# A change to a kernel

A Trainium2 kernel in raw Bass. Each change is traced through the code before it is run; then its result is given, and at the end why.

## The inputs

From the reference program:

~~~python
kernel_name = 'mk_decoder_postln_d1_seqx_r4_6f8ad3'
~~~

The reference program's inputs, by name, type and shape:

~~~text
x: float32 [1, 2048, 256]
ctx_1024: float32 [1, 1601, 256]
mask_Bx1x1xS2_bf1: bool [1, 1, 1, 1601]
L0_attn_qkv_w: float32 [768, 256]
L0_attn_proj_w: float32 [256, 256]
L0_attn_proj_b: float32 [256]
L0_attn_slopes: float32 [16]
L0_xattn_Wq: float32 [256, 256]
L0_xattn_Wk: float32 [256, 256]
L0_xattn_Wv: float32 [256, 256]
L0_xattn_Wo: float32 [256, 256]
L0_ffn_router_w: float32 [8, 256]
L0_ffn_w1: float32 [8, 1024, 256]
L0_ffn_b1: float32 [8, 1024]
L0_ffn_w2: float32 [8, 256, 1024]
L0_ffn_b2: float32 [8, 256]
~~~

## The kernel

This version passes the check below. Parts that the changes do not touch are left out, as marked.

~~~python
from contextlib import ExitStack
import concourse.bass as bass
from concourse import mybir
import numpy as np
ALU = mybir.AluOpType
ACT = mybir.ActivationFunctionType
AX = mybir.AxisListType
F32 = mybir.dt.float32
F32R = mybir.dt.float32r
BF16 = mybir.dt.bfloat16
U8 = mybir.dt.uint8
I32 = mybir.dt.int32
P = 128
N = 2048
C = 256
# ... lines 16 to 20 left out
TT = N // P
QB = 512
NQB = N // QB
E = 8
F = 1024
FT = F // P
SB = 256
# ... lines 28 to 33 stand in the diff
S0 = 13
HL = 2
BIAS_ROWS = 4
PAIR_ROWS = 3 * D
M_ROWS = BIAS_ROWS + PAIR_ROWS
S_ROWS = M_ROWS + HL
HALF = N // 2
SUM_AT = 2
LEAD = 5
RING = 3
PRING = 12
XRING = CT * N // QB
SBANKS = 3
RSLOTS = 2
TABLE = N - P + HALF
XCH = 402
MASKED = -1.0e38
SCALE = float(D) ** -0.5
MAX_BIAS = 8.0
EPS = 1e-5
HEADS_LOOPED = 12
class Plan:
# ... lines 56 to 66 left out
        order = sorted(range(first, end), key=lambda n: n ^ swap)
# ... lines 68 to 76 left out
    def ring_items(self, b, h):
        whole = isinstance(h, int)
        items = []
        slot = b + LEAD
# ... lines 81 to 105 left out
        before = h - 1
# ... lines 107 to 112 left out
        before = h - 1
# ... lines 114 to 116 left out
SELF = Plan(TT, QB, True)
CROSS = Plan(NXP // P, XCH, False)
def layer(nc, x, xT, ctxT, mask, wqkvT, wrotT, wpT, bp, slopes, xwqT, xwkT, xwvT, xwoT, rT, w1T, b1T, w2T, b2,
          cosT, sinT, constQ, constQX, constKL, constK0, ones3, ident, identb, dist, distT, sel, pick, out):
    with ExitStack() as ctx:
        def sb(name, shape, dt=F32):
            return ctx.enter_context(nc.sbuf_tensor(name, shape, dt))
        def ps(name, shape, dt=F32):
            return ctx.enter_context(nc.psum_tensor(name, shape, dt))
        def sem(name):
            return ctx.enter_context(nc.semaphore(name))
        X = sb("X", [P, TT, C])
# ... lines 129 to 135 stand in the diff
        idf = sb("idf", [P, P])
        ATT = sb("ATT", [P, 2, CT, P])
# ... lines 138 to 140 left out
        G = sb("G", [P, TT, E])
        top = sb("top", [P, TT, 1])
        persistent, sb = sb, lambda name, shape, dt=F32: attention_memory.enter_context(nc.sbuf_tensor(name, shape, dt))
# ... lines 144 to 149 left out
        QO = oper[:, 0:RING * HALF].rearrange("p (r n) -> p r n", r=RING)
# ... lines 151 to 156 left out
        PT = [flatXT[:, i * QB:(i + 1) * QB] for i in range(XRING)] + [late[:, i, :] for i in range(PRING - XRING)]
        QF = late[:, 0:3, :]
        scratch = late[:, 3, :]
        VS = sb("VS", [P, RING, TT, 2 * D])
# ... lines 161 to 169 left out
        base = sb("base", [P, TABLE])
# ... lines 171 to 173 left out
        OS = sb("OS", [P, QB])
# ... lines 175 to 189 left out
        skip = [sb("skip", [P, 2 * QB], BF16)[:, :], wset[:, TABLE:TABLE + QB].bitcast(BF16)]
# ... lines 191 to 196 left out
        pickS = sb("pickS", [6 * H, 3])
        attention_memory.close()
# ... lines 199 to 214 stand in the diff
        ones = sb("ones", [P, P])
        steps = sb("steps", [P, E])
        over = sb("over", [P, E, E])
        tiles = sb("tiles", [P, E])
        ends = sb("ends", [P, 2, E])
        start = sb("start", [P, E])
# ... lines 221 to 231 stand in the diff
        R = [banks[:, (SBANKS + 2 * i) * QB:(SBANKS + 2 * i + 2) * QB] for i in range(RSLOTS)]
        OA = B[7]
        O = B[6:8]
        qD = nc.dram_tensor("qD", [HL, C, N], F32).ap()
        kD = nc.dram_tensor("kD", [HL, C, N], F32).ap()
        qxD = nc.dram_tensor("qxD", [HL, C, N], F32).ap()
# ... lines 238 to 245 stand in the diff
        s_k = sem("constants_loaded")
        s_seen = sem("biased_chunk_seen")
# ... lines 248 to 254 left out
        s_m = sem("misc_constants_loaded")
# ... lines 256 to 271 left out
        s_tr = sem("attention_transposed")
        s_att = sem("attention_transpose_saved")
        s_pj = sem("output_projected")
        s_ln = sem("norm_chain")
        s_var = sem("variance_ready")
        s_sd = sem("deviation_ready")
        s_xn = sem("stream_normed")
        s_xt = sem("stream_transposed")
        s_xts = sem("stream_transpose_saved")
        s_log = sem("logits_ready")
        s_gl = sem("logits_saved")
# ... lines 283 to 312 stand in the diff
                self.loaded = [sem(f"{name}_operands_loaded{i}") for i in range(RING)]
# ... lines 314 to 326 left out
                self.cols = sem(f"{name}_shift_cols_ready")
# ... lines 328 to 344 left out
        def _(sp):
# ... lines 346 to 350 left out
            sp.dma_start(CX[:, :, 0:NX], ctxT.rearrange("(k p) n -> p k n", p=P)).then_inc(s_c, 16)
# ... lines 352 to 358 stand in the diff
                for n, (kind, half, c0, w) in enumerate(items):
# ... lines 360 to 372 left out
            sp.dma_start(X[:, :, :], x.rearrange("(t p) c -> p t c", p=P)).then_inc(s_m, 16)
            def attention_loads(A, plan, qsrc, ksrc):
                alibi = A is SA
                QF32, KF32 = QO.bitcast(F32), KO.bitcast(F32)
                def load(h, c):
                    head = bass.ds(h * D, D)
                    ld = A.loaded[c]
                    for g in range(2):
                        q = QF32[64 * g + BIAS_ROWS:64 * g + M_ROWS, c, :]
                        k = KF32[64 * g + BIAS_ROWS:64 * g + M_ROWS, c, 0:plan.nk * P]
                        cols = slice(g * HALF, (g + 1) * HALF)
                        sp.dma_start(q[0:2 * D, :], qsrc[0:2, head, cols]).then_inc(ld, 16)
                        sp.dma_start(q[2 * D:3 * D, :], qsrc[0, head, cols]).then_inc(ld, 16)
                        sp.dma_start(k[0:2 * D, :], ksrc[0:1, head, :].to_broadcast([2, D, plan.nk * P])).then_inc(ld, 16)
                        sp.dma_start(k[2 * D:3 * D, :], ksrc[1, head, :]).then_inc(ld, 16)
                        if alibi:
                            sp.dma_start(KF32[64 * g + 1:64 * g + BIAS_ROWS:2, c, :],
                                         slD[bass.ds(h * 6, 6), :][0:4:2, :]).then_inc(ld, 16)
                def place_shift(h, c):
                    if alibi:
                        sp.wait_ge(A.freed, plan.max_end(h))
                        for g in range(2):
                            cols = slice(g * HALF, (g + 1) * HALF)
                            q = QF32[64 * g:64 * g + BIAS_ROWS, c, :]
                            sp.dma_start(q[0:BIAS_ROWS:2, :], slD[bass.ds(h * 6, 6), cols][0:4:2, :]).then_inc(A.shift_loaded, 16)
                            sp.dma_start(q[1:BIAS_ROWS:2, :], negD[:, cols].to_broadcast([2, HALF])).then_inc(A.shift_loaded, 16)
# ... lines 399 to 432 left out
                    sp.dma_start(KO.bitcast(F32)[64 * g:64 * g + 1, r, 0:NXP], mRow.bitcast(F32)).then_inc(s_mrow, 16)
# ... lines 434 to 443 stand in the diff
                e = sp.value_load(own[0:1, i:i + 1], min_val=0, max_val=E - 1)
                if i >= 2:
                    sp.wait_ge(s_hid, (i - 1) * PB)
                sp.dma_start(W1[:, b, :, :], w1T[bass.ds(e * C, C), :].rearrange("(k p) f -> p k f", p=P)).then_inc(s_w1[b], 16)
# ... lines 448 to 472 stand in the diff
        def _(pool):
            pool.dma_start(slB[:, :], slopes.partition_broadcast(P)).then_inc(s_k, 16)
            pool.dma_start(slRow[:, 0:1],
                           slopes.rearrange("(h s o) -> h s o", s=1, o=1).to_broadcast([H, 6, 1])).then_inc(s_k, 16)
            pool.dma_start(mU8[:, :], mask).then_inc(s_k, 16)
            for dst, src in ((idf, ident), (idb, identb), (dTS, distT), (pickS, pick)):
                pool.dma_start(dst[:, :], src).then_inc(s_k, 16)
            pool.iota(posS, pattern=[[1, N]], base=0, channel_multiplier=0, allow_small_or_imprecise_dtypes=True).then_inc(s_rows, 1)
            pool.wait_ge(s_rows, 1)
            pool.iota(negS, pattern=[[-1, N]], base=0, channel_multiplier=0, allow_small_or_imprecise_dtypes=True).then_inc(s_rows, 1)
# ... lines 483 to 488 left out
            pool.iota(base[:, :], pattern=[[1, TABLE]], base=P - N, channel_multiplier=-1,
                      allow_small_or_imprecise_dtypes=True).then_inc(s_base, 1)
            pool.wait_ge(s_base, 1)
            pool.tensor_scalar(base[:, :], base[:, :], 0.0, None, ALU.min).then_inc(s_base, 1)
            pool.wait_ge(s_base, 2)
            def clear(r):
                pool.tensor_scalar(QO[:, r, :], base[:, 0:HALF], 0.0, None, ALU.mult)
                pool.tensor_scalar(KO[:, r, :], base[:, 0:N], 0.0, 1.0, ALU.mult, ALU.add).then_inc(s_clear, 1)
            for r in range(RING):
                clear(r)
            def attention(A, plan, V):
# ... lines 500 to 502 left out
                def stage(h, c):
                    if alibi:
                        pool.tensor_tensor(DB[:, c, :], dTS[:, :], sl8[:, bass.ds(h, 1)].to_broadcast([P, P]), ALU.mult)
                    pool.tensor_copy(VS[:, c, 0:nk, 0:D], V[:, 0:nk, bass.ds(h * D, D)]).then_inc(A.v, 1)
                def table(h, c, piece):
                    lo, hi = cuts[piece], cuts[piece + 1]
                    dst = table0 if isinstance(h, int) and h == 0 else tables[c]
                    pool.tensor_tensor(dst[:, lo:hi], base[:, lo:hi], sl8[:, bass.ds(h, 1)].to_broadcast([P, hi - lo]),
                                       ALU.mult).then_inc(A.table, 1)
# ... lines 512 to 540 left out
                if alibi:
# ... lines 542 to 550 left out
                        pool.wait_ge(s_st[i], 16 * (NPREP // 3))
                    for h in range(1, RING):
# ... lines 553 to 559 stand in the diff
                else:
                    for h in range(RING):
# ... lines 562 to 567 left out
            for r in range(RING):
                for g in range(2):
                    pool.tensor_scalar(QO[64 * g:64 * g + 1, r, :], base[64 * g:64 * g + 1, 0:HALF], 0.0, 1.0,
                                       ALU.mult, ALU.add).then_inc(s_qone, 1)
                    pool.wait_ge(s_qone, 2 * r + g + 1)
# ... lines 573 to 578 stand in the diff
            pool.iota(count[:, :], pattern=[[1, NTILES]], base=0, channel_multiplier=0,
                      allow_small_or_imprecise_dtypes=True).then_inc(s_aux, 1)
# ... lines 581 to 600 stand in the diff
                for n, (kind, half, c0, w) in enumerate(items):
                    i = first + n
# ... lines 603 to 606 left out
                    for k in range(CT):
                        mm = pe.matmul(B[2 * (i % 2)][:, 0:w], wt[:, k, off + half * P:off + (half + 1) * P],
                                       src[:, k, c0:c0 + w], start=(k == 0), stop=(k == CT - 1))
                    if kind in "qk":
                        for k in range(CT):
                            mm = pe.matmul(B[2 * (i % 2) + 1][:, 0:w], wrot[:, k, off + half * P:off + (half + 1) * P],
                                           src[:, k, c0:c0 + w], start=(k == 0), stop=(k == CT - 1))
                    mm.then_inc(s_prep, 1)
            def v_proj(src, wt, off, n, first):
                for t in range(n):
# ... lines 617 to 619 left out
                    for k in range(CT):
                        mm = pe.matmul(B[4 + i % 2][:, 0:C], src[:, k, t * P:(t + 1) * P], wt[:, k, off:off + C],
                                       start=(k == 0), stop=(k == CT - 1))
                    mm.then_inc(s_v, 1)
# ... lines 624 to 631 left out
            def attention(A, plan):
                alibi = A is SA
                nk, ch = plan.nk, plan.chunk
                def ring_item(item, pos, bank, h, c):
                    kind, a, b, ahead, edge = item
                    slot = R[bank % RSLOTS]
                    if not isinstance(pos, int) or pos >= RSLOTS:
                        pe.wait_ge(A.freed, pos + (1 - RSLOTS))
                    if kind == "max":
# ... lines 641 to 645 left out
                        for n in range(2):
                            k0 = (2 * b + n) * ch
                            mm = pe.matmul(slot[:, n * QB:n * QB + ch], QO[64 * g:64 * g + M_ROWS, c2, col:col + P],
# ... lines 649 to 655 left out
                    else:
                        pe.wait_ge(A.saved, h + (1 + ahead))
                        for t in range(4):
                            mm = pe.transpose(slot[:, t * P:(t + 1) * P], OS[:, t * P:(t + 1) * P], idf[:, :])
# ... lines 660 to 680 left out
                def pv_batch(b, h, c):
# ... lines 682 to 684 left out
                    for n in range(4):
                        qb = plan.order(b)[n]
                        mm = pe.matmul(OA[32 * qb:32 * qb + 32, :], VS[:, c, b, :], PT[(c * plan.nu + 4 * b + n) % PRING],
# ... lines 688 to 729 left out
            def project_norm(call, A, plan, w):
                pe.wait_ge(A.freed, plan.ring_before(H) + 1)
                b0 = call * TT
                for s in range(TT + 3):
                    if s < TT:
                        if s >= 2:
                            pe.wait_ge(s_att, b0 + s - 1)
                        for k in range(CT):
                            mm = pe.transpose(B[s % 2][:, k * P:(k + 1) * P], AT[:, s, k * P:(k + 1) * P], idf[:, :])
                        mm.then_inc(s_tr, 1)
                    t = s - 1
                    if 0 <= t < TT:
                        pe.wait_ge(s_att, b0 + t + 1)
                        if t >= 2:
                            pe.wait_ge(s_xn, b0 + t - 1)
                        for k in range(CT):
                            mm = pe.matmul(B[2 + t % 2][:, 0:C], ATT[:, t % 2, k, :], w[:, k, :],
                                           start=(k == 0), stop=(k == CT - 1))
                        mm.then_inc(s_pj, 1)
                    t = s - 3
                    if 0 <= t < TT:
                        pe.wait_ge(s_xn, b0 + t + 1)
                        if t >= 2:
                            pe.wait_ge(s_xts, b0 + t - 1)
                        for k in range(CT):
                            mm = pe.transpose(O[t % 2][:, k * P:(k + 1) * P], X[:, t, k * P:(k + 1) * P], idf[:, :])
                        mm.then_inc(s_xt, 1)
# ... lines 757 to 762 left out
            pe.wait_ge(s_xn, TT)
# ... lines 764 to 770 left out
            for t in range(TT):
                for k in range(CT):
                    mm = pe.matmul(B[4][:, t * E:(t + 1) * E], XT[:, k, t * P:(t + 1) * P], rS[:, k, :],
                                   start=(k == 0), stop=(k == CT - 1), skip_group_check=True)
            mm.then_inc(s_log, 1)
            pe.wait_ge(s_aux, 4)
            pe.wait_ge(s_cnt, 1)
# ... lines 778 to 802 stand in the diff
                pe.wait_ge(s_w1[b], 32 * (i // 2 + 1))
                pe.wait_ge(s_xss, i + 1)
                for n in range(PB):
                    if i >= 1:
                        pe.wait_ge(s_gelu, (i - 1) * PB + n + 1)
                    for q in range(2):
                        f = 2 * n + q
                        for k in range(CT):
                            mm = pe.matmul(HB[n][:, q * SB:(q + 1) * SB], W1[:, b, k, f * P:(f + 1) * P], XST[:, b, k, :],
                                           start=(k == 0), stop=(k == CT - 1), skip_group_check=True)
# ... lines 813 to 823 stand in the diff
                    mm.then_inc(s_moe, 1)
            transpose_tile(0)
            for i in range(NTILES):
                first_layer(i)
                if i + 1 < NTILES:
# ... lines 829 to 831 left out
            second_layer(NTILES - 1)
        @block.scalar
        def _(act):
            def prep(items, first):
                for n, (kind, half, c0, w) in enumerate(items):
# ... lines 837 to 840 left out
                    act.activation(parts[:, i % 3, 0, 0:w], QF[:, i % 3, 0:w], ACT.Copy).then_inc(s_hi, 1)
            def v_save(V, n, first):
                for t in range(n):
                    i = first + t
                    act.wait_ge(s_v, i + 1)
                    act.activation(V[:, t, :], B[4 + i % 2][:, 0:C], ACT.Copy).then_inc(s_vs, 1)
            HB = B[0:4]
# ... lines 848 to 851 left out
            def attention(A, plan):
                def save(h):
# ... lines 854 to 856 left out
                    act.activation(OS[:, :], OA, ACT.Copy).then_inc(A.saved, 1)
# ... lines 858 to 872 left out
            def root(i):
                act.wait_ge(s_var, i + 1)
                act.activation(var[:, i % 2, 1:2], var[:, i % 2, 0:1], ACT.Sqrt).then_inc(s_sd, 1)
            def transposes(call):
                b0 = call * TT
                for s in range(TT + 3):
                    if s < TT:
                        act.wait_ge(s_tr, b0 + s + 1)
                        if s >= 2:
                            act.wait_ge(s_pj, b0 + s - 1)
                        act.activation(ATT[:, s % 2, :, :].rearrange("p k j -> p (k j)"), B[s % 2][:, 0:C],
                                       ACT.Copy).then_inc(s_att, 1)
                    if 1 <= s <= TT:
                        root(b0 + s - 1)
                    t = s - 3
                    if t >= 0:
                        act.wait_ge(s_xt, b0 + t + 1)
                        act.activation(XT[:, :, t * P:(t + 1) * P], O[t % 2][:, 0:C].rearrange("p (k j) -> p k j", k=CT),
                                       ACT.Copy).then_inc(s_xts, 1)
# ... lines 892 to 894 left out
            attention(XA, CROSS)
# ... lines 896 to 909 stand in the diff
                act.wait_ge(s_w1[b], 32 * (i // 2 + 1))
                for n in range(PB):
                    act.wait_ge(s_hid, i * PB + n + 1)
                    if i >= 2 and n == 0:
                        act.wait_ge(s_moe, (i - 1) * HB2)
                    for q in range(2):
                        f = 2 * n + q
                        ins = act.activation(HID[:, b, f, :], HB[n][:, q * SB:(q + 1) * SB], ACT.Gelu, bias=b1E[:, b, f:f + 1])
# ... lines 918 to 925 stand in the diff
            def link(ins, s):
                links[s] = links.get(s, 0) + 1
                ins.then_inc(s, 1)
                dve.wait_ge(s, links[s])
            def prep(items, first):
                n = len(items)
                for s in range(n + 1):
                    if s < n:
# ... lines 934 to 938 left out
                        if kind in "qk":
# ... lines 940 to 942 left out
                            ins = dve.tensor_tensor(T2[:, i % 2, 0:w], B[2 * (i % 2) + 1][:, 0:w], sinS[:, c0:c0 + w], ALU.mult)
                            ins.then_inc(s_prepfree, 1)
                            dve.wait_ge(s_prepfree, i + 1)
                            dve.tensor_tensor(QF[:, i % 3, 0:w], T1[:, i % 2, 0:w], T2[:, i % 2, 0:w], ALU.add).then_inc(s_q, 1)
                        else:
                            dve.tensor_scalar(QF[:, i % 3, 0:w], B[2 * (i % 2)][:, 0:w], SCALE if kind == "xq" else 1.0, None,
                                              ALU.mult).then_inc(s_prepfree, 1)
# ... lines 950 to 965 left out
            dve.tensor_scalar(slopeF, slopeF, slRow[:, 6:7], None, ALU.mult).then_inc(s_sl, 1)
# ... lines 967 to 977 left out
            def attention(A, plan):
                alibi = A is SA
                ch = plan.chunk
                def ring_item(item, pos, bank, h, c):
                    kind, a, b, ahead, edge = item
                    slot = R[bank % RSLOTS]
# ... lines 984 to 1019 left out
                def step(h, c, turn):
                    pos, bank, off = plan.ring_before(h), plan.static_before(h, c), 0
                    for b in range(plan.nb):
                        if alibi:
                            tile = S[(c * plan.nu + 4 * b) % SBANKS][:, b % 4 * P:(b % 4 + 1) * P]
                            dve.wait_ge(A.scores, plan.nu * h + (4 * b + 1))
                            dve.tensor_tensor(tile, tile, DB[:, c, :], ALU.add).then_inc(A.biased, 1)
# ... lines 1027 to 1036 left out
            def norms(call):
                for s in range(TT + 1):
                    if s < TT:
                        b = s % 2
                        y = X[:, s, :] if call < 2 else AT[:, s, :]
                        if call < 2:
                            dve.wait_ge(s_pj, call * TT + s + 1)
                            link(dve.tensor_tensor(y, B[2 + b][:, 0:C], y, ALU.add), s_ln)
                        link(dve.bn_stats(stats[:, b, :], y), s_ln)
                        link(dve.bn_aggr(agg[:, b, :], stats[:, b, :]), s_ln)
                        dve.tensor_scalar(var[:, b, 0:1], agg[:, b, 1:2], EPS, None, ALU.add).then_inc(s_var, 1)
                    if s >= 1:
                        t, b = s - 1, (s - 1) % 2
                        y = X[:, t, :] if call < 2 else AT[:, t, :]
                        dve.wait_ge(s_sd, call * TT + t + 1)
                        link(dve.reciprocal(var[:, b, 2:3], var[:, b, 1:2]), s_ln)
                        link(dve.scalar_tensor_tensor(out=var[:, b, 3:4], in0=var[:, b, 2:3], scalar=var[:, b, 2:3],
                                                      in1=var[:, b, 0:1], op0=ALU.mult, op1=ALU.mult), s_ln)
                        link(dve.tensor_scalar(var[:, b, 3:4], var[:, b, 3:4], -0.5, 1.5, ALU.mult, ALU.add), s_ln)
                        link(dve.tensor_tensor(var[:, b, 4:5], var[:, b, 2:3], var[:, b, 3:4], ALU.mult), s_ln)
                        dve.tensor_scalar(X[:, t, :], y, agg[:, b, 0:1], var[:, b, 4:5], ALU.subtract, ALU.mult).then_inc(s_xn, 1)
            attention(SA, SELF)
            dve.wait_ge(s_xb, 1)
            norms(0)
# ... lines 1061 to 1068 stand in the diff
                ins.then_inc(s_gc, 1)
                dve.wait_ge(s_gc, gc[0])
            dve.wait_ge(s_log, 1)
            dve.tensor_copy(L[:, :, :], B[4][:, 0:TT * E].rearrange("p (t e) -> p t e", e=E)).then_inc(s_gl, 1)
            dve.wait_ge(s_gl, 1)
            glink(dve.tensor_reduce(top[:, :, 0], L[:, :, :], AX.X, ALU.max))
            glink(dve.tensor_tensor(cmp_[:, :, :], L[:, :, :], top[:, :, :].to_broadcast([P, TT, E]), ALU.subtract))
            glink(dve.memset(rank[:, :, :], 0.0))
            for j in range(E):
                lj = L[:, :, j:j + 1]
                if j + 1 < E:
                    glink(dve.tensor_tensor(beat[:, :, j + 1:E], lj.to_broadcast([P, TT, E - 1 - j]), L[:, :, j + 1:E], ALU.is_ge))
# ... lines 1081 to 1090 left out
            dve.tensor_tensor(held[:, :], before[:, side, TT - 1, :], rank[:, TT - 1, :], ALU.add).then_inc(s_cnt, 1)
# ... lines 1092 to 1095 left out
            dve.tensor_tensor(G[:, :, :], G[:, :, :], top[:, :, :].to_broadcast([P, TT, E]), ALU.mult).then_inc(s_g, 1)
            dve.wait_ge(s_g, 1)
            dve.wait_ge(s_order, 1)
            dve.wait_ge(s_aux, 3)
# ... lines 1100 to 1103 left out
            glink(dve.tensor_copy(ends[:, 0, :], tiles[:, :]))
            turn = 0
            for d in (1, 2, 4):
                glink(dve.tensor_copy(ends[:, 1 - turn, 0:d], ends[:, turn, 0:d]))
                glink(dve.tensor_tensor(ends[:, 1 - turn, d:E], ends[:, turn, d:E], ends[:, turn, 0:E - d], ALU.add))
                turn = 1 - turn
            glink(dve.tensor_tensor(start[:, :], ends[:, turn, :], tiles[:, :], ALU.subtract))
            glink(dve.tensor_scalar(start[:, :], start[:, :], float(SB), 1.0, ALU.mult, ALU.add))
            glink(dve.tensor_tensor(start[:, :], B[5][:, 0:E], start[:, :], ALU.add))
            glink(dve.tensor_tensor(place[:, :, :], before[:, side, :, :], start[:, :].unsqueeze(1).to_broadcast([P, TT, E]), ALU.add))
            glink(dve.tensor_tensor(place[:, :, :], place[:, :, :], rank[:, :, :], ALU.mult))
# ... lines 1115 to 1148 stand in the diff
    pos = np.arange(N)
    inv = (np.float32(1.0) / np.float32(10000.0) ** (np.arange(0, D, 2, dtype=np.float32) / np.float32(D))).astype(np.float32)
    freqs = (pos.astype(np.float32)[:, None] * inv[None, :]).astype(np.float32)
    cos, sin = np.cos(freqs).T, np.sin(freqs).T
    root = np.float32(SCALE ** 0.5)
    cosT = np.tile(np.concatenate([cos, cos]), (P // D, 1)).astype(np.float32) * root
    sinT = np.tile(np.concatenate([-sin, sin]), (P // D, 1)).astype(np.float32) * root
    hi, lo = pos // P * P, pos % P
    q = np.zeros((S0, N), np.float32)
    kl = np.zeros((S0, N), np.float32)
# ... lines 1159 to 1205 left out
~~~

## The check

Each version is built for the chip and then run in the instruction-level simulator with its race detector on. The run must end, and the outputs must be finite and agree with the reference within bounds. A version can fail by a data race, a semaphore race, a deadlock, NaN or inf, wrong values, a read of memory that it has not written, or a refusal by the build. The simulator fills memory that was never written with NaN and refuses most reads of bytes that still belong to an earlier tile. The race detector takes semaphore waits and drains, with what follows from them, as order. Queue order serves between TensorE's matmuls and transposes, except in the row-tile case below; on another engine it does not order a compute instruction's write after an earlier compute instruction's read, whatever the distance. It also counts as data races, when nothing orders them, two engines on one PSUM bank and 32-partition quadrant, reads included; two matmuls from different row tiles of one tiling mode into one bank and quadrant; and two Pool instructions in which different Q7 cores both read or both write the same 16 partitions, the cores being counted from each operand's start partition. A wait on an engine's compute instruction covers its earlier compute instructions. Most reads of SBUF or PSUM bytes last written under another tensor's name are refused, padding included.

## Change 1, to the kernel above

~~~diff
--- before.py
+++ after.py
@@ -28,6 +28,10 @@
 HB2 = SB // P
 NTILES = 2 * N // SB + E - 1
 NSLOT = NTILES * SB
+NBLK = NSLOT // P
+ROWS = N + P
+XSLOTS = 4
+ROUND = 12582912.0
 PB = FT // 2
 PARTS = 3
 MASK_ROW = 12
@@ -129,7 +133,6 @@
         AT = sb("AT", [P, TT, C])
         XT = sb("XT", [P, CT, N])
         xwo = sb("xwo", [P, CT, C])
-        b2S = sb("b2S", [E, C])
         b1S = sb("b1S", [P, E * FT])
         b1E = sb("b1E", [P, 2, FT])
         rS = sb("rS", [P, CT, E])
@@ -199,16 +202,16 @@
         sb = persistent
         W1 = sb("W1", [P, 2, CT, F])
         W2 = sb("W2", [P, 2, FT, C])
-        XS = sb("XS", [P, 2, HB2, C])
+        XS = sb("XS", [P, XSLOTS, HB2, C])
         XST = sb("XST", [P, 2, CT, SB])
         HID = sb("HID", [P, 2, FT, SB])
+        YB = sb("YB", [P, HB2, C])
         YS = sb("YS", [P, 2, HB2, C])
-        YG = sb("YG", [P, 4, C])
+        b2E = sb("b2E", [P, 2, C])
         L = sb("L", [P, TT, E])
         rank = sb("rank", [P, TT, E])
         cmp_ = sb("cmp", [P, TT, E])
         beat = sb("beat", [P, TT, E])
-        GT = sb("GT", [E, N])
         before = sb("before", [P, 2, TT, E])
         held = sb("held", [P, E])
         lower = sb("lower", [P, P])
@@ -221,11 +224,28 @@
         place = sb("place", [P, TT, E])
         chosen = sb("chosen", [P, 2, TT])
         gate2 = sb("gate2", [P, 2, TT])
-        slot = sb("slot", [P, 2, TT], I32)
         count = sb("count", [1, NTILES])
         past = sb("past", [1, NTILES, E])
         ownF = sb("ownF", [1, NTILES])
         own = sb("own", [1, NTILES], I32)
+        blank = sb("blank", [P, C])
+        seatLo = sb("seatLo", [P, P])
+        seatHi = sb("seatHi", [P, NBLK])
+        tokens = sb("tokens", [P, TT])
+        spare = sb("spare", [P, 1])
+        hi0 = sb("hi0", [P, 2, TT])
+        hi1 = sb("hi1", [P, 2, TT])
+        hi = sb("hi", [P, 2, TT])
+        lo = sb("lo", [P, 2, TT])
+        OL = sb("OL", [P, 2 * TT, P])
+        OH = sb("OH", [P, 2 * TT, NBLK])
+        OV = sb("OV", [P, 2, 2 * TT, NBLK])
+        empty = sb("empty", [P, NBLK])
+        owner = sb("owner", [P, NBLK], I32)
+        gateS = sb("gateS", [P, NBLK])
+        statsF = sb("statsF", [P, TT, 6])
+        aggF = sb("aggF", [P, TT, 2])
+        varF = sb("varF", [P, 6, TT])
         banks = ps("banks", [P, 8 * QB])
         B = [banks[:, i * QB:(i + 1) * QB] for i in range(8)]
         S = B[0:SBANKS]
@@ -238,8 +258,8 @@
         kxD = nc.dram_tensor("kxD", [HL, C, NXP], F32).ap()
         slD = nc.dram_tensor("slD", [6 * H, N], F32).ap()
         negD = nc.dram_tensor("negD", [1, N], F32).ap()
-        xsD = nc.dram_tensor("xsD", [NSLOT, C], F32).ap()
-        ysD = nc.dram_tensor("ysD", [NSLOT, C], F32).ap()
+        xnD = nc.dram_tensor("xnD", [ROWS, C], F32).ap()
+        sumD = nc.dram_tensor("sumD", [ROWS, C], F32).ap()
         s_w = sem("weights_loaded")
         s_x = sem("stream_loaded")
         s_c = sem("context_loaded")
@@ -283,30 +303,34 @@
         s_gc = sem("gate_chain")
         s_ge = sem("gate_exp")
         s_g = sem("gates_ready")
-        s_gt = sem("gates_transposed")
-        s_gts = sem("gates_transpose_saved")
-        s_b2 = sem("bias_mix_ready")
-        s_acc0 = sem("experts_sum_started")
-        s_zslot = sem("slots_cleared")
-        s_zero2 = sem("clear_tile_ready")
         s_aux = sem("order_constants_ready")
         s_cnt = sem("held_counts_ready")
         s_order = sem("order_bases_ready")
-        s_slot = sem("slots_ready")
         s_own = sem("tile_experts_ready")
-        s_disp = sem("rows_dispatched")
         s_w1 = [sem(f"first_weights_loaded{i}") for i in range(2)]
         s_w2 = [sem(f"second_weights_loaded{i}") for i in range(2)]
-        s_xs = [sem(f"slot_rows_loaded{i}") for i in range(2)]
+        s_xs = [sem(f"slot_rows_loaded{i}") for i in range(XSLOTS)]
+        s_blank = sem("blank_rows_ready")
+        s_xnd = sem("stream_rows_stored")
+        s_hot = sem("slot_digits_spread")
+        s_own1 = sem("slot_owners_ready")
+        s_own2 = sem("slot_gates_ready")
+        s_idx = sem("owner_rows_ready")
+        s_gateS = sem("slot_gates_saved")
+        s_gtv = sem("gate_values_spread")
+        s_yrd = sem("expert_rows_read")
+        s_add = sem("expert_rows_added")
+        s_fin = [sem(f"sum_rows_loaded{i}") for i in range(TT // 4)]
+        s_varF = sem("last_variance_ready")
+        s_sdF = sem("last_deviation_ready")
+        s_nF = sem("last_scales_ready")
+        s_outn = sem("output_rows_normed")
         s_xst = sem("slot_rows_transposed")
         s_xss = sem("slot_rows_saved")
         s_hid = sem("hidden_ready")
         s_gelu = sem("gelu_done")
         s_moe = sem("expert_rows_ready")
         s_ysv = sem("expert_rows_saved")
-        s_yst = [sem(f"expert_rows_stored{i}") for i in range(2)]
-        s_yg = [sem(f"expert_rows_gathered{i}") for i in range(4)]
-        s_mix = sem("expert_rows_added")
         s_out = sem("output_stored")
         class Att:
             def __init__(self, name):
@@ -352,7 +376,6 @@
             for w, src in ((xwk, xwkT), (xwv, xwvT), (xwq, xwqT), (wp, wpT), (xwo, xwoT)):
                 sp.dma_start(w[:, :, :], src.rearrange("(k p) n -> p k n", p=P)).then_inc(s_c, 16)
             sp.dma_start(bpS[:, :], bp.partition_broadcast(P)).then_inc(s_m, 16)
-            sp.dma_start(b2S[:, :], b2).then_inc(s_m, 16)
             sp.dma_start(b1S[:, :], b1T).then_inc(s_m, 16)
             sp.dma_start(rS[:, :, :], rT.rearrange("(k p) n -> p k n", p=P)).then_inc(s_m, 16)
             def store_parts(items, first):
@@ -434,10 +457,13 @@
             store_parts(PREP2, NPREP)
             stored(NPREP + len(PREP2))
             attention_loads(XA, CROSS, qxD, kxD)
-            sp.wait_ge(s_tr, TT + 1)
-            sp.wait_ge(s_zero2, 1)
-            sp.dma_start(xsD.rearrange("(p s) c -> p s c", p=P),
-                         YG[:, 0:1, :].to_broadcast([P, NSLOT // P, C])).then_inc(s_zslot, 16)
+            sp.wait_ge(s_blank, 1)
+            for rows_ in (xnD, sumD):
+                sp.dma_start(rows_[N:ROWS, :], blank[:, :]).then_inc(s_xnd, 16)
+            for t in range(TT):
+                sp.wait_ge(s_xn, TT + t + 1)
+                for rows_ in (xnD, sumD):
+                    sp.dma_start(rows_[t * P:(t + 1) * P, :], X[:, t, :]).then_inc(s_xnd, 16)
             sp.wait_ge(s_own, 1)
             def load_tile(i):
                 b = i % 2
@@ -448,25 +474,20 @@
                 if i >= 2:
                     sp.wait_ge(s_gelu, (i - 1) * PB)
                 sp.dma_start(b1E[:, b, :], b1T[:, bass.ds(e * FT, FT)]).then_inc(s_w1[b], 16)
-                if i == 0:
-                    sp.wait_ge(s_disp, 16 * 2 * TT)
-                sp.dma_start(XS[:, b, :, :], xsD[i * SB:(i + 1) * SB, :].rearrange("(j p) c -> p j c", p=P)).then_inc(s_xs[b], 16)
                 if i >= 2:
                     sp.wait_ge(s_moe, (i - 1) * HB2)
                 sp.dma_start(W2[:, b, :, :], w2T[bass.ds(e * F, F), :].rearrange("(f p) c -> p f c", p=P)).then_inc(s_w2[b], 16)
-            def store_tile(i):
-                b = i % 2
-                sp.wait_ge(s_ysv, (i + 1) * HB2)
-                sp.dma_start(ysD[i * SB:(i + 1) * SB, :].rearrange("(j p) c -> p j c", p=P), YS[:, b, :, :]).then_inc(s_yst[b], 16)
-            load_tile(0)
-            load_tile(1)
-            for i in range(2, NTILES):
+                if i >= 2:
+                    sp.wait_ge(s_yrd, (i - 1) * HB2)
+                sp.dma_start(b2E[:, b, :], b2[bass.ds(e, 1), :].to_broadcast([P, C])).then_inc(s_w2[b], 16)
+            for i in range(NTILES):
                 load_tile(i)
-                store_tile(i - 2)
-            store_tile(NTILES - 2)
-            store_tile(NTILES - 1)
+            sp.wait_ge(s_add, 16 * HB2 * NTILES)
+            for g in range(TT // 4):
+                sp.dma_start(AT[:, 4 * g:4 * g + 4, :],
+                             sumD[4 * g * P:4 * (g + 1) * P, :].rearrange("(t p) c -> p t c", p=P)).then_inc(s_fin[g], 16)
             for t in range(TT):
-                sp.wait_ge(s_xn, 2 * TT + t + 1)
+                sp.wait_ge(s_outn, t + 1)
                 sp.dma_start(out[t * P:(t + 1) * P, :], X[:, t, :]).then_inc(s_out, 16)
             sp.wait_ge(s_out, 16 * TT)
         @block.gpsimd
@@ -553,7 +574,7 @@
                         stage(h, h)
                         for piece in range(8):
                             table(h, h, piece)
-                    pool.wait_ge(s_m, 16 * 5)
+                    pool.wait_ge(s_m, 16 * 4)
                     pool.tensor_tensor(X[:, :, :], X[:, :, :], bpS[:, :].unsqueeze(1).to_broadcast([P, TT, C]), ALU.add).then_inc(s_xb, 1)
                     pool.wait_ge(A.table, 8 * RING)
                     pool.wait_ge(s_xb, 1)
@@ -573,6 +594,7 @@
             pool.wait_ge(SA.pv, SELF.nb * H)
             attention(XA, CROSS, VX)
             pool.wait_ge(s_tr, TT + 1)
+            pool.memset(blank[:, :], 0.0).then_inc(s_blank, 1)
             pool.memset(ones[:, :], 1.0).then_inc(s_aux, 1)
             pool.iota(steps[:, :], pattern=[[SB, E]], base=0, channel_multiplier=0,
                       allow_small_or_imprecise_dtypes=True).then_inc(s_aux, 1)
@@ -581,20 +603,34 @@
             pool.wait_ge(s_aux, 3)
             pool.affine_select(lower[:, :], ones[:, :], pattern=[[1, P]], compare_op=ALU.is_gt, fill=0.0,
                                base=0, channel_multiplier=-1).then_inc(s_aux, 1)
-            pool.wait_ge(s_zslot, 16)
-            pool.wait_ge(s_slot, 1)
-            pool.wait_ge(s_xn, 2 * TT)
-            for t in range(TT):
-                for k in range(2):
-                    pool.indirect_dma_start(xsD[:, :], bass.IndirectOffsetOnAxis(ap=slot[:, k, t:t + 1], axis=0),
-                                            X[:, t, :], None).then_inc(s_disp, 16)
-            for b in range(2):
-                pool.wait_ge(s_yst[b], 16 * ((NTILES + 1 - b) // 2))
-            for n in range(2 * TT):
-                if n >= 4:
-                    pool.wait_ge(s_mix, n - 3)
-                pool.indirect_dma_start(YG[:, n % 4, :], None, ysD[:, :],
-                                        bass.IndirectOffsetOnAxis(ap=slot[:, n % 2, n // 2:n // 2 + 1], axis=0)).then_inc(s_yg[n % 4], 16)
+            pool.iota(seatLo[:, :], pattern=[[1, P]], base=1, channel_multiplier=0,
+                      allow_small_or_imprecise_dtypes=True).then_inc(s_aux, 1)
+            pool.iota(seatHi[:, :], pattern=[[1, NBLK]], base=0, channel_multiplier=0,
+                      allow_small_or_imprecise_dtypes=True).then_inc(s_aux, 1)
+            pool.iota(tokens[:, :], pattern=[[P, TT]], base=1, channel_multiplier=1,
+                      allow_small_or_imprecise_dtypes=True).then_inc(s_aux, 1)
+            pool.iota(spare[:, :], pattern=[[1, 1]], base=N + 1, channel_multiplier=1,
+                      allow_small_or_imprecise_dtypes=True).then_inc(s_aux, 1)
+            def gather(i):
+                for j in range(HB2):
+                    blk = i * HB2 + j
+                    pool.indirect_dma_start(XS[:, i % XSLOTS, j, :], None, xnD[:, :],
+                                            bass.IndirectOffsetOnAxis(ap=owner[:, blk:blk + 1], axis=0)).then_inc(s_xs[i % XSLOTS], 16)
+            pool.wait_ge(s_xnd, 16 * 2 * (TT + 1))
+            pool.wait_ge(s_idx, 1)
+            for i in range(XSLOTS):
+                gather(i)
+            for i in range(NTILES):
+                if i + XSLOTS < NTILES:
+                    pool.wait_ge(s_xst, i + 1)
+                    gather(i + XSLOTS)
+                if i:
+                    pool.wait_ge(s_add, 16 * HB2 * i)
+                for j in range(HB2):
+                    blk = i * HB2 + j
+                    pool.wait_ge(s_ysv, blk + 1)
+                    pool.indirect_dma_start(sumD[:, :], bass.IndirectOffsetOnAxis(ap=owner[:, blk:blk + 1], axis=0),
+                                            YS[:, i % 2, j, :], None, compute_op=ALU.add).then_inc(s_add, 16)
         @block.tensor
         def _(pe):
             def prep(items, first):
@@ -778,25 +814,25 @@
             pe.matmul(B[5][:, 0:E], lower[:, :], held[:, :], start=True, stop=True, skip_group_check=True)
             pe.matmul(B[5][:, E:2 * E], ones[:, :], held[:, :], start=True, stop=True,
                       skip_group_check=True).then_inc(s_order, 1)
-            pe.wait_ge(s_g, 1)
-            for t in range(TT):
-                mm = pe.transpose(B[t // 4][0:E, (t % 4) * P:(t % 4 + 1) * P], G[:, t, :], idf[:, :])
-            mm.then_inc(s_gt, 1)
-            pe.wait_ge(s_gts, 4)
-            for t in range(TT):
-                if t >= 2:
-                    pe.wait_ge(s_acc0, t - 1)
-                pe.matmul(O[t % 2][:, 0:C], GT[:, t * P:(t + 1) * P], b2S[:, :], start=True, stop=True).then_inc(s_b2, 1)
-            pe.wait_ge(s_acc0, TT)
+            for n in range(2 * TT):
+                if n % 8 == 0:
+                    pe.wait_ge(s_hot, n // 8 + 1)
+                mm = pe.matmul(B[0][:, 0:NBLK], OL[:, n, :], OV[:, 0, n, :], start=(n == 0), stop=(n + 1 == 2 * TT))
+            mm.then_inc(s_own1, 1)
+            pe.wait_ge(s_gtv, 1)
+            for n in range(2 * TT):
+                mm = pe.matmul(B[1][:, 0:NBLK], OL[:, n, :], OV[:, 1, n, :], start=(n == 0), stop=(n + 1 == 2 * TT))
+            mm.then_inc(s_own2, 1)
+            pe.wait_ge(s_idx, 1)
+            pe.wait_ge(s_gateS, 1)
             HB, OB = B[0:4], B[4:6]
             def transpose_tile(i):
-                b = i % 2
-                pe.wait_ge(s_xs[b], 16 * (i // 2 + 1))
+                pe.wait_ge(s_xs[i % XSLOTS], 16 * HB2 * (i // XSLOTS + 1))
                 if i >= 1:
                     pe.wait_ge(s_xss, i)
                 for k in range(CT):
                     for j in range(HB2):
-                        mm = pe.transpose(B[6][:, k * SB + j * P:k * SB + (j + 1) * P], XS[:, b, j, k * P:(k + 1) * P], idf[:, :])
+                        mm = pe.transpose(B[6][:, k * SB + j * P:k * SB + (j + 1) * P], XS[:, i % XSLOTS, j, k * P:(k + 1) * P], idf[:, :])
                 mm.then_inc(s_xst, 1)
             def first_layer(i):
                 b = i % 2
@@ -813,11 +849,11 @@
                     mm.then_inc(s_hid, 1)
             def second_layer(i):
                 b = i % 2
-                pe.wait_ge(s_w2[b], 16 * (i // 2 + 1))
+                pe.wait_ge(s_w2[b], 32 * (i // 2 + 1))
                 pe.wait_ge(s_gelu, (i + 1) * PB)
                 for j in range(HB2):
                     if i >= 1:
-                        pe.wait_ge(s_ysv, (i - 1) * HB2 + j + 1)
+                        pe.wait_ge(s_yrd, (i - 1) * HB2 + j + 1)
                     for f in range(FT):
                         mm = pe.matmul(OB[j][:, 0:C], HID[:, b, f, j * P:(j + 1) * P], W2[:, b, f, :],
                                        start=(f == 0), stop=(f == FT - 1))
@@ -896,14 +932,16 @@
             transposes(1)
             act.wait_ge(s_gc, 2)
             act.activation(G[:, :, :], cmp_[:, :, :], ACT.Exp).then_inc(s_ge, 1)
-            act.wait_ge(s_gt, 1)
-            for j in range(4):
-                act.activation(GT[:, j * QB:(j + 1) * QB], B[j][0:E, :], ACT.Copy).then_inc(s_gts, 1)
             def save_rows(i):
                 act.wait_ge(s_xst, i + 1)
                 if i >= 2:
                     act.wait_ge(s_hid, (i - 1) * PB)
                 act.activation(XST[:, i % 2, :, :].rearrange("p k n -> p (k n)"), B[6][:, 0:CT * SB], ACT.Copy).then_inc(s_xss, 1)
+            def normalize(g):
+                act.wait_ge(s_nF, g + 1)
+                for t in range(4 * g, 4 * g + 4):
+                    act.activation(X[:, t, :], AT[:, t, :], ACT.Identity, bias=varF[:, 5, t:t + 1],
+                                   scale=varF[:, 4, t:t + 1]).then_inc(s_outn, 1)
             save_rows(0)
             for i in range(NTILES):
                 b = i % 2
@@ -918,8 +956,13 @@
                     ins.then_inc(s_gelu, 1)
                 if i + 1 < NTILES:
                     save_rows(i + 1)
-            for t in range(TT):
-                root(2 * TT + t)
+            for g in range(TT // 4):
+                cols = slice(4 * g, 4 * g + 4)
+                act.wait_ge(s_varF, g + 1)
+                act.activation(varF[:, 1, cols], varF[:, 0, cols], ACT.Sqrt).then_inc(s_sdF, 1)
+                if g:
+                    normalize(g - 1)
+            normalize(TT // 4 - 1)
         @block.vector
         def _(dve):
             links = {}
@@ -1061,8 +1104,6 @@
             prep(PREP2, NPREP)
             attention(XA, CROSS)
             norms(1)
-            dve.wait_ge(s_tr, TT + 1)
-            dve.memset(YG[:, 0, :], 0.0).then_inc(s_zero2, 1)
             gc = [0]
             def glink(ins):
                 gc[0] += 1
@@ -1115,34 +1156,76 @@
             glink(dve.tensor_reduce(chosen[:, 1, :], place[:, :, :], AX.X, ALU.max))
             glink(dve.tensor_reduce(chosen[:, 0, :], place[:, :, :], AX.X, ALU.add))
             glink(dve.tensor_tensor(chosen[:, 0, :], chosen[:, 0, :], chosen[:, 1, :], ALU.subtract))
-            dve.tensor_scalar(slot[:, :, :], chosen[:, :, :], -1.0, None, ALU.add).then_inc(s_slot, 1)
             glink(dve.tensor_tensor(past[:, :, :], count[:, :].unsqueeze(2).to_broadcast([1, NTILES, E]),
                                     ends[0:1, turn, :].unsqueeze(1).to_broadcast([1, NTILES, E]), ALU.is_ge))
             glink(dve.tensor_reduce(ownF[:, :], past[:, :, :], AX.X, ALU.add))
             dve.tensor_scalar(own[:, :], ownF[:, :], float(E - 1), None, ALU.min).then_inc(s_own, 1)
+            dve.wait_ge(s_aux, 8)
+            glink(dve.tensor_scalar(hi0[:, :, :], chosen[:, :, :], 1.0 / P, -(P // 2 + 0.5) / P, ALU.mult, ALU.add))
+            glink(dve.tensor_scalar(hi1[:, :, :], hi0[:, :, :], ROUND, None, ALU.add))
+            glink(dve.tensor_scalar(hi[:, :, :], hi1[:, :, :], -ROUND, None, ALU.add))
+            glink(dve.scalar_tensor_tensor(out=lo[:, :, :], in0=hi[:, :, :], scalar=-float(P), in1=chosen[:, :, :],
+                                           op0=ALU.mult, op1=ALU.add))
+            hiN = hi[:, :, :].rearrange("p k t -> p (k t)").unsqueeze(2)
+            loN = lo[:, :, :].rearrange("p k t -> p (k t)").unsqueeze(2)
+            for k in range(2):
+                own_, tok = slice(k * TT, (k + 1) * TT), tokens[:, :].unsqueeze(2).to_broadcast([P, TT, NBLK])
+                glink(dve.tensor_tensor(OH[:, own_, :], hiN[:, own_, :].to_broadcast([P, TT, NBLK]),
+                                        seatHi[:, :].unsqueeze(1).to_broadcast([P, TT, NBLK]), ALU.is_equal))
+                glink(dve.tensor_tensor(OV[:, 0, own_, :], OH[:, own_, :], tok, ALU.mult))
+                for q in range(2):
+                    eight = slice(k * TT + 8 * q, k * TT + 8 * q + 8)
+                    dve.tensor_tensor(OL[:, eight, :], loN[:, eight, :].to_broadcast([P, 8, P]),
+                                      seatLo[:, :].unsqueeze(1).to_broadcast([P, 8, P]), ALU.is_equal).then_inc(s_hot, 1)
             glink(dve.tensor_tensor(beat[:, :, :], place[:, :, :], chosen[:, 1, :].unsqueeze(2).to_broadcast([P, TT, E]), ALU.is_equal))
             glink(dve.tensor_tensor(beat[:, :, :], beat[:, :, :], G[:, :, :], ALU.mult))
             glink(dve.tensor_reduce(gate2[:, 1, :], beat[:, :, :], AX.X, ALU.add))
             glink(dve.tensor_tensor(beat[:, :, :], G[:, :, :], beat[:, :, :], ALU.subtract))
             glink(dve.tensor_reduce(gate2[:, 0, :], beat[:, :, :], AX.X, ALU.add))
-            for t in range(TT):
-                dve.wait_ge(s_b2, t + 1)
-                dve.tensor_tensor(AT[:, t, :], O[t % 2][:, 0:C], X[:, t, :], ALU.add).then_inc(s_acc0, 1)
-            dve.wait_ge(s_acc0, TT)
+            dve.wait_ge(s_own1, 1)
+            glink(dve.scalar_tensor_tensor(out=empty[:, :], in0=B[0][:, 0:NBLK], scalar=0.0,
+                                           in1=spare[:, :].to_broadcast([P, NBLK]), op0=ALU.is_equal, op1=ALU.mult))
+            dve.scalar_tensor_tensor(out=owner[:, :], in0=B[0][:, 0:NBLK], scalar=-1.0, in1=empty[:, :],
+                                     op0=ALU.add, op1=ALU.add).then_inc(s_idx, 1)
+            dve.tensor_tensor(OV[:, 1, :, :], OH[:, :, :],
+                              gate2[:, :, :].rearrange("p k t -> p (k t)").unsqueeze(2).to_broadcast([P, 2 * TT, NBLK]),
+                              ALU.mult).then_inc(s_gtv, 1)
+            dve.wait_ge(s_own2, 1)
+            dve.tensor_copy(gateS[:, :], B[1][:, 0:NBLK]).then_inc(s_gateS, 1)
+            dve.wait_ge(s_gateS, 1)
             for i in range(NTILES):
                 for j in range(HB2):
-                    dve.wait_ge(s_moe, i * HB2 + j + 1)
+                    blk = i * HB2 + j
+                    dve.wait_ge(s_moe, blk + 1)
+                    if i == 0 or j == 0:
+                        dve.wait_ge(s_w2[i % 2], 32 * (i // 2 + 1))
+                    dve.tensor_tensor(YB[:, j, :], B[4 + j][:, 0:C], b2E[:, i % 2, :], ALU.add).then_inc(s_yrd, 1)
                     if i >= 2 and j == 0:
-                        dve.wait_ge(s_yst[i % 2], 16 * (i // 2))
-                    dve.tensor_copy(YS[:, i % 2, j, :], B[4 + j][:, 0:C]).then_inc(s_ysv, 1)
-            for n in range(2 * TT):
-                dve.wait_ge(s_yg[n % 4], 16 * (n // 4 + 1))
-                if n % 2:
-                    dve.wait_ge(s_mix, n)
-                dve.scalar_tensor_tensor(out=AT[:, n // 2, :], in0=YG[:, n % 4, :], scalar=gate2[:, n % 2, n // 2:n // 2 + 1],
-                                         in1=AT[:, n // 2, :], op0=ALU.mult, op1=ALU.add).then_inc(s_mix, 1)
-            dve.wait_ge(s_mix, 2 * TT)
-            norms(2)
+                        dve.wait_ge(s_add, 16 * HB2 * (i - 1))
+                    dve.wait_ge(s_yrd, blk + 1)
+                    dve.tensor_scalar(YS[:, i % 2, j, :], YB[:, j, :], gateS[:, blk:blk + 1], None, ALU.mult).then_inc(s_ysv, 1)
+            def spread(g):
+                dve.wait_ge(s_fin[g], 16)
+                for t in range(4 * g, 4 * g + 4):
+                    link(dve.bn_stats(statsF[:, t, :], AT[:, t, :]), s_ln)
+                for t in range(4 * g, 4 * g + 4):
+                    link(dve.bn_aggr(aggF[:, t, :], statsF[:, t, :]), s_ln)
+                dve.tensor_scalar(varF[:, 0, 4 * g:4 * g + 4], aggF[:, 4 * g:4 * g + 4, 1], EPS, None, ALU.add).then_inc(s_varF, 1)
+            def scales(g):
+                c = slice(4 * g, 4 * g + 4)
+                dve.wait_ge(s_sdF, g + 1)
+                link(dve.reciprocal(varF[:, 2, c], varF[:, 1, c]), s_ln)
+                link(dve.tensor_tensor(varF[:, 3, c], varF[:, 2, c], varF[:, 2, c], ALU.mult), s_ln)
+                link(dve.tensor_tensor(varF[:, 3, c], varF[:, 3, c], varF[:, 0, c], ALU.mult), s_ln)
+                link(dve.tensor_scalar(varF[:, 3, c], varF[:, 3, c], -0.5, 1.5, ALU.mult, ALU.add), s_ln)
+                link(dve.tensor_tensor(varF[:, 4, c], varF[:, 2, c], varF[:, 3, c], ALU.mult), s_ln)
+                dve.scalar_tensor_tensor(out=varF[:, 5, c], in0=aggF[:, c, 0], scalar=-1.0, in1=varF[:, 4, c],
+                                         op0=ALU.mult, op1=ALU.mult).then_inc(s_nF, 1)
+            for g in range(TT // 4):
+                spread(g)
+                if g:
+                    scales(g - 1)
+            scales(TT // 4 - 1)
 def _tables():
     def bf(v):
         return (np.ascontiguousarray(v, dtype=np.float32).view(np.uint32) >> 16).astype(np.uint16)
~~~

### Trace

1. The diff in order.
 - Constants NBLK, ROWS, XSLOTS, ROUND are added.
 - b2S, YG, GT and slot go; XS grows to four slots. YB, b2E, blank, seat tables, OL, OH, OV, owner, gateS and varF appear.
 - DRAM xsD and ysD become xnD and sumD.
 - Semaphores are renamed and added.
 - SP stores X rows into both DRAM tensors, loads b2E, and loads AT from sumD at the end.
 - The s_m wait drops from 5 to 4 loads.
 - Pool gathers by owner and scatters with add.
 - PE builds owners in B[0] and gates in B[1].
 - ACT gets a four-group final norm.
 - DVE builds digits, expert rows and final statistics.

2. Sizes. NTILES = 4096/256 + 7 = 23, NSLOT = 5888, NBLK = 46, ROWS = 2176. The large new tiles per partition are OL 32·128·4 = 16384 bytes, OV 11776, OH 5888, XS 8192. With W1, W2 and HID at 16 KiB each, the expert section is near 110 KiB, and the persistent tiles X, AT and XT add 48 KiB. That leaves tens of KiB below 208.

3. Are the digits right? `chosen` is slot+1 = 128m + r, r in 1..128. hi0 = m + (r − 64.5)/128, within 0.497 of m, and adding then subtracting 12582912 in two instructions rounds to m. lo = r; `seatLo` starts at 1 and `seatHi` at 0. Slot 0 gives (0, 1), slot 5887 gives (45, 128). The contraction over 128 tokens per n, with 32 n, puts token+1 at partition lo−1, column hi. The values reach 2048 against 0/1. Digits hold.

4. Are the OL and OV operands ready? PE waits `s_hot` n//8+1. OH and OV for k=0 precede the first two OL writes on DVE, so 1 and 2 cover n 0–15; 3 and 4 cover 16–31. OV[:, 1] is guarded by s_gtv. The seat, token and spare iotas raise s_aux to 8, which DVE awaits.

5. Can PSUM banks collide? B[0] and B[1] are different banks, and PE writes B[1] only after `s_gtv`, which is past DVE's reads of B[0]. The first layer rewrites B[0..3] only after s_idx and s_gateS, both past the DVE reads. B[4] and B[5] are rewritten after `s_yrd` (i−1)·2+j+1, that is, after the add that read them. No collision.

6. SP stores. Two blank stores plus 16·2 row stores give 34 increments of 16 = 544, and Pool waits `16 * 2 * (TT + 1)` = 544. `blank` is written by Pool before s_blank, after the wait on s_tr. All of sumD and xnD are written before any gather or accumulate.

7. XS slots. Tile 0 takes slot 0 with two DMAs, and PE waits 32. Tile 4 is gathered after s_xst ≥ 1; PE then waits 64. Tile 22 uses slot 2 and waits 32·6 = 192. Each wait asks for the full count, and the next use is issued only after PE's transpose. Closed.

8. Weights and bias. s_w2 gets 32 per tile; the b2E reload waits s_yrd (i−1)·2, meaning tile i−2 has been read. The W2 reload for i+2 waits s_moe (i+1)·2, after PE already saw the full 32·(i//2+1), so later increments cannot stand in for a missing b2E.

9. YB on one engine: does the write of YB[:, 0] at tile 1 follow its read at tile 0 in recognised order? DVE waits s_yrd ≥ 2 after the (0,1) add, which comes later than the (0,0) scaling and therefore covers it. For YB[:, 1], the wait ≥ 3 covers the (0,1) scaling. YS slot 0 at tile 2 waits s_add ≥ 32, both scatters of tile 0; at tile 22, 32·21 = 672, tiles 0–20. Closed.

10. Deadlock? Pool at tile i asks for s_xst i+1, whose gather was issued four tiles ahead, then s_add of older tiles, then s_ysv. SP's load for tile 2 needs only tile 0's progress, tile 1 being already issued. No cycle appears. Left-out s_m waits, if any, are not visible.

11. Final norm. SP waits s_add ≥ 16·2·23 = 736, then loads AT in four groups. varF steps are linked; scale is varF[4], bias −mean·rstd. ACT writes X after s_nF, long after the stores of X landed. Values fit.

12. The scatter-add. Pool runs `if i: pool.wait_ge(s_add, 16 * HB2 * i)`, then for j = 0, 1 waits s_ysv blk+1 and issues an accumulating DMA into sumD through owner[:, blk]. Nothing makes j=1 wait for j=0's s_add. Do the two name common rows? Real tokens: one tile holds one expert, so its tokens are distinct. Different tiles are ordered by s_add.

13. Empty seats: `spare` is N+1+p by partition, so owner = 0 − 1 + N+1+p = N+p in every empty column. Within one DMA the rows differ by p. Between columns 2i and 2i+1 they do not: an empty seat at partition p in both columns names row 2048+p twice. Used tiles are the sum of ceil(n_e/256), between 16 and 23; reaching 23 needs almost every expert to spill barely over a tile. Ordinary counts leave one or more trailing tiles wholly empty, such as tile 22. There columns 44 and 45 both hold 2048..2175, all 128 rows twice.

14. Does another line order those two? s_ysv concerns DVE's YS writes only; both may be ready before the first scatter ends. The Trainium skill's DMA page says that two DMAs through one engine are not ordered, and that an accumulate beside another access to the same bytes needs a wait on the earlier semaphore. The addends are zero (gateS = 0), so the values survive, but both DMAs read and write the same DRAM bytes. The old dispatch issued 32 unordered scatters into `xsD[:, :]`, but to unique slots, which shows only that whole-tensor overlap is not what counts.

15. Weighing. Ranges, waits, space and values close. The open place is the pair of accumulates of one tile on the spare rows of sumD, unordered whatever the schedule once a tile is empty. The forecast is a data race in DRAM; the doubt is whether accumulates at indirect rows are compared.

Verdict before the run: it fails with a data race (chance of passing: 37 in 100).

### Result

The version failed with a data race.

~~~text
RaceCondition: Single-core race (core 0)
READ(sumD) without proper synchronization with prior op WRITE(sumD) that updates expert_rows_added to 16, but this READ only waited on expert_rows_added >= 0. Both are SDMA packets (numbered per (queue, engine) ring, over the whole run, in the order their producers registered them): prior is packet #17 on SWDGE queue 0 (qPoolDynamic) engine 14; current is packet #18 on SWDGE queue 0 (qPoolDynamic) engine 14: same ring (engine 14), but no packet from #17 up to (not including) #18 carries DMB, and a bit on the later packet itself orders nothing before it. Remedy: DMB on the earlier packet (or on [cut]
Prior Instruction I-2584 :  PL DMACopy out=[dt.float32@sumD_set:[[256, 2176], [1, 256]]] in=[dt.float32@YS_set:[[1024, 128], [1, 256]], dt.int32@owner_set:[[46, 128], [1, 1]], R[Pool_last_index_2582]] queue=qPoolDynamic mode=Copy oob_is_err=True cce_op=AluOpType.add single_packet=False ant_dge_precooked=False  update:S[expert_rows_added]+=16
Current Instruction I-2588 :  PL DMACopy out=[dt.float32@sumD_set:[[256, 2176], [1, 256]]] in=[dt.float32@YS_set+256:[[1024, 128], [1, 256]], dt.int32@owner_set+1:[[46, 128], [1, 1]], R[Pool_last_index_2586]] queue=qPoolDynamic mode=Copy oob_is_err=True cce_op=AluOpType.add single_packet=False ant_dge_precooked=False  update:S[expert_rows_added]+=16
~~~

## Trying a fix

Steps 12 to 14 found it. I-2584 and I-2588 are tile 0's scatters (`owner_set` and `+1`, `YS_set` and `+256`), packets #17 and #18 on engine 14; the second waited on `expert_rows_added` >= 0, not 16. The pair falls in tile 0, not a trailing tile; the remedy is cut.

~~~diff
--- before.py
+++ after.py
@@ -625,8 +625,8 @@
                     pool.wait_ge(s_xst, i + 1)
                     gather(i + XSLOTS)
-                if i:
-                    pool.wait_ge(s_add, 16 * HB2 * i)
                 for j in range(HB2):
                     blk = i * HB2 + j
+                    if blk:
+                        pool.wait_ge(s_add, 16 * blk)
                     pool.wait_ge(s_ysv, blk + 1)
                     pool.indirect_dma_start(sumD[:, :], bass.IndirectOffsetOnAxis(ap=owner[:, blk:blk + 1], axis=0),
~~~

Scatter blk now waits for 16 * blk, the full count of all earlier scatters, so every pair of accumulates into sumD is ordered whichever rows it names. At j = 0 this equals the old wait, 32 * i. The increments form a chain, so the DVE waits and SP's 736 stay exact. The added wait depends only on earlier scatters, already issued, so no cycle arises from it. The remaining doubt is a later fault in the final norm or the values. Chance of passing: 80 in 100.

The patched version passed the check.

The run confirms that waiting for `16 * blk` before every scatter but the first satisfies the race detector, and that no second fault showed; the patched version was not run on a chip. It cures the fault at the one printed place that accumulates into sumD. It gives up the overlap of the two scatters of a tile, also where their rows are distinct. The rest of the change stays.

## Why change 1 failed

With `compute_op=ALU.add` a scatter reads its destination and writes it later. Within one ring a read after an earlier write is not ordered, and across engines nothing is. The Trainium skill's DMA page gives the remedy: wait for the earlier DMA's full completion count.

Before the change the dispatch was made of plain scatters into unique slots of xsD, and the expert rows were added by DVE in AT, with waits on `s_mix`. No DMA read what another had written without a wait.

On a chip the printed code points to no damage. Within a tile, token rows should be distinct. Empty seats go to rows N+p with gate 0, so they add zero, and the final loads read only rows below N. Lost adds need shared bytes. Which rows columns 0 and 1 held is not printed, and no chip run is shown.

The trace in hindsight. Step 12 decided it: "Nothing makes j=1 wait for j=0's s_add", with step 14 excluding `s_ysv`.

Step 15 is too narrow in its condition, "once a tile is empty", which is enough for shared rows but was not needed for the report: the reported pair is blocks 0 and 1, and tile 0 always holds at least one token row, since the first used tile belongs to an expert with a nonzero count. Step 13's columns 44 and 45 are a possible later pair, not the one met. The patched version orders that pair too.

Step 14's "whole-tensor overlap is not what counts" was inferred from plain scatters, which do not read their destination. The message prints all 2176 rows as the output of both instructions. The result settles the stated doubt: the checker does compare indirect accumulates.

To carry over. When a plain indirect scatter is turned into an accumulating one, check that each such DMA is ordered, as by a wait for the full completion count, after every earlier DMA, accumulating or plain, that reads or writes destination bytes it may share, including those inside one loop trip and on the first trip. Rows that are distinct need no such wait on a chip.
